# A change to a kernel

A Trainium2 kernel in raw Bass for eight cores. Each change is traced through the code before it is run; then its result is given, and at the end why.

## The inputs

From the reference program:

~~~python
kernel_name = 'mk_sandwich_d1_jaxref_r8_811da1'
~~~

The reference program's inputs, by name, type and shape, before any split over the cores:

~~~text
L0_attn_x: float32 [4, 1024, 128]
L0_attn_w_attn: float32 [384, 128]
L0_attn_b_attn: float32 [384]
L0_attn_w_proj: float32 [128, 128]
L0_attn_b_proj: float32 [128]
L0_attn_w_assign: float32 [64, 128]
L0_ffn_ln1_g: float32 [128]
L0_ffn_ln1_b: float32 [128]
L0_ffn_w_qkv: float32 [128, 384]
L0_ffn_b_qkv: float32 [384]
L0_ffn_w_o: float32 [128, 128]
L0_ffn_b_o: float32 [128]
L0_ffn_ln2_g: float32 [128]
L0_ffn_ln2_b: float32 [128]
L0_ffn_gate_w: float32 [128, 8]
L0_ffn_gate_b: float32 [8]
L0_ffn_W1: float32 [8, 128, 512]
L0_ffn_b1: float32 [8, 512]
L0_ffn_W2: float32 [8, 512, 128]
L0_ffn_b2: float32 [8, 128]
~~~

## The kernel

This version passes the check below. Parts that the changes do not touch are left out, as marked.

~~~python
import struct
from typing import Callable
from dataclasses import dataclass
import concourse.bass as bass
from concourse import mybir
from contextlib import ExitStack
P = 128
B, T, C = 4, 1024, 128
CORES = 8
OWN = B * T // CORES
H, D = 16, 8
HG, J = 4, 4
NT, NOWN = T // P, OWN // P
NCL, GS = 64, 32
NTPC = T // NCL
NCPG = GS // NTPC
NG = T // GS
E, DFF = 8, 512
FC = DFF // P
TK = T + NCL
PARTS = 3
PAIRS = [(1, 3), (1, 2), (1, 1), (2, 1), (3, 1), (2, 2)]
ROWS = len(PAIRS) * D
KROWS = ROWS + PARTS
MASKS = 64
MAX0, MAX1 = MASKS + ROWS, MASKS + KROWS
NOCT = P // NTPC
KSPAN = (NG // 2 - 1) * NCPG + GS
TABS = 8 + GS + 2 * KSPAN + NCL + NOCT
HW = 32
SCALE = float(D) ** -0.5
EPS = 1e-5
NEG = -1e30
TWO_ONES = struct.unpack("f", struct.pack("I", 0x3F803F80))[0]
fp32 = mybir.dt.float32
bf16 = mybir.dt.bfloat16
ALU = mybir.AluOpType
ACT = mybir.ActivationFunctionType
AX = mybir.AxisListType
LN_AND_EXP = 6
def over(ap, n, axis=1):
    a = ap.unsqueeze(axis)
    s = list(a.shape)
    s[axis] = n
    return a.broadcast_to(s)
class Chain:
    def __init__(self, eng, sem, n=0):
        self.eng, self.sem, self.n = eng, sem, n
    def __call__(self, ins):
        self.n += 1
        ins.then_inc(self.sem, 1)
        self.eng.wait_ge(self.sem, self.n)
class Buffers:
    pass
def program(nc, A, out):
    ctx = ExitStack()
    v = Buffers()
    with ctx:
        def sb(name, shape, dt=fp32):
            return ctx.enter_context(nc.sbuf_tensor(name, shape, dt))
        v.sem = lambda name: ctx.enter_context(nc.semaphore(name))
        dram = lambda name, shape: nc.dram_tensor(name, shape, bf16, kind="Internal").ap()
# ... lines 63 to 66 left out
        v.ps = ctx.enter_context(nc.psum_tensor("ps", [P, 8, 512], fp32))
# ... lines 68 to 71 left out
        v.hT = sb("hT", [P, T])
# ... lines 73 to 80 left out
        def carve(n):
            place[0] += n
            return work[:, place[0] - n:place[0]]
# ... lines 84 to 92 left out
        v.wp, v.wo = sb("wp", [P, C]), sb("wo", [P, C])
        v.bprow, v.borow = sb("bprow", [P, C]), sb("borow", [P, C])
# ... lines 95 to 97 left out
        v.QF2, v.QR2, v.KF2, v.KR2 = (sb(n, [P, 512]) for n in ("QF2", "QR2", "KF2", "KR2"))
        v.Qp2, v.Kp2 = (sb(n, [P, PARTS, 512], bf16) for n in ("Qp2", "Kp2"))
# ... lines 100 to 104 left out
        def table(n):
            place[0] += n
            return tabs[:, place[0] - n:place[0]]
        v.tabs = tabs
        v.cols, v.qtab, v.ktab, v.ctab, v.ind = (table(n) for n in (8, GS, 2 * KSPAN, NCL, NOCT))
        (v.BQ1, v.BK1, v.BQ2, v.BK2, v.G1, v.B1, v.G2, v.B2) = range(8)
# ... lines 111 to 125 left out
        v.Y = v.was
# ... lines 127 to 137 left out
        v.stored_q2, v.stored_k2 = v.sem("query_parts2_stored"), [v.sem(f"key_parts2_half{h}_stored") for h in range(2)]
# ... lines 139 to 145 left out
            def _(sp):
                for stage in stages:
                    stage.sync(sp)
            @block.scalar
            def _(act):
                for stage in stages:
                    stage.scalar(act)
            @block.gpsimd
            def _(pool):
                for stage in stages:
                    stage.gpsimd(pool)
            @block.vector
            def _(dve):
                for stage in stages:
                    stage.vector(dve)
            @block.tensor
            def _(pe):
                for stage in stages:
                    stage.tensor(pe)
# ... lines 165 to 171 left out
def nothing(eng):
    pass
def row_stats(dve, chain, v, src, n):
    for t in range(n):
        last = dve.bn_stats(v.stat[:, t, :], src(t))
    chain(last)
    for t in range(n):
        last = dve.bn_aggr(v.mv[:, t, :], v.stat[:, t, :])
    return last
def bank(v, i, n=2):
    return v.ps[:, i:i + n, :].rearrange("p a n -> p (a n)")
def keep_busy(pe, v, i, n):
    for _ in range(n):
        pe.matmul(v.ps[:, i, :], v.fill[:, 0:P], v.fill[:, :], start=True, stop=True)
def sliding(ap, at, n, step, width):
    a = ap[:, at:at + width]
    return bass.AP(a.tensor, a.offset, [a.ap[0], [step, n], [1, width]])
def inverse_root(act, logged, n, log, out, variance, eps, scale=1.0):
    act.activation(log, variance, ACT.Ln, bias=eps[:, 0:1], scale=scale).then_inc(logged, 1)
    act.wait_ge(logged, n)
    return act.activation(out, log, ACT.Exp, scale=-0.5)
def prepare1(A, v):
    S = {n: v.sem(f"p1_{n}") for n in (
# ... lines 195 to 199 left out
    KC = v.KF[:, T:TK]
# ... lines 201 to 217 left out
    def store(eng, n):
        for a in range(PARTS):
            eng.wait_ge(ready["q", a], n + 1)
            store_part(eng, v.q1_dram[n], 0, a, v.Qp[:, a, cols(n)]).then_inc(v.q_stored[n], 16)
            eng.wait_ge(ready["k", a], n + 1)
            store_part(eng, v.k1_dram[n], 1, a, v.Kp[:, a, cols(n)]).then_inc(v.k_stored[n], 16)
    def copy_query_masks(act, g):
        first = 0 if g else 1
        act.activation(v.Qst[0:MASKS, 0, g, first:J], over(v.Qst[0:MASKS, 0, 0, 0, :], J - first), ACT.Copy)
    def copy_key_masks(act, g):
        first = 0 if g else 1
        act.activation(v.Kst[0:MASKS, g, first:J].bitcast(fp32), over(v.Kst[0:MASKS, 0, 0, :].bitcast(fp32), J - first),
                       ACT.Copy).then_inc(v.masked0, 1)
    def scalar(act):
        v.load_tables(act)
        for n in range(2):
            act.wait_ge(S["aggr"], n + 1)
            inverse_root(act, S["log"], n + 1, v.small[:, 0, n * 4:n * 4 + 4], v.small[:, 1, n * 4:n * 4 + 4],
                         v.mv[:, n * 4:n * 4 + 4, 1], v.eps).then_inc(S["root"], 1)
            act.wait_ge(S["turned"], n + 1)
            act.activation(v.hT[:, cols(n)], v.ps[:, n, :], ACT.Copy).then_inc(S["hT"], 1)
            if n == 0:
                act.dma_start(v.Qst[0:MASKS, 1].rearrange("p g j n -> p (g j) n"), over(qm[:, cols(1)], H)).then_inc(v.masked, 16)
        act.wait_ge(v.mask_loaded, 32)
        copy_query_masks(act, 0)
        for n in range(2):
            act.wait_ge(S["qf"], n + 1)
            act.activation(v.Qp[:, 0, cols(n)], v.QF[:, cols(n)], ACT.Copy).then_inc(ready["q", 0], 1)
            act.wait_ge(S["kf"], n + 1)
            act.activation(v.Kp[:, 0, cols(n)], v.KF[:, cols(n)], ACT.Copy).then_inc(ready["k", 0], 1)
            if n == 0:
                act.wait_ge(S["shifted"], 1)
                act.activation(v.wT[:, :], v.sm[:, :], ACT.Exp).then_inc(S["ex"], 1)
                copy_key_masks(act, 0)
            else:
                act.wait_ge(S["cx_ps"], 1)
                act.activation(v.cxT[:, :].rearrange("p (a c) -> p a c", a=2), over(v.ps[:, 1, 0:NCL], 2), ACT.Copy)\
                   .then_inc(S["cx"], 1)
            act.wait_ge(S["qr"], n + 1)
            act.activation(v.Qp[:, 1, cols(n)], v.QR[:, cols(n)], ACT.Copy).then_inc(ready["q", 1], 1)
            act.wait_ge(S["kr"], n + 1)
            act.activation(v.Kp[:, 1, cols(n)], v.KR[:, cols(n)], ACT.Copy).then_inc(ready["k", 1], 1)
        for a in range(PARTS):
            act.wait_ge(v.kc_ready, a + 1)
# ... lines 262 to 270 left out
    def gpsimd(pool):
        chain = Chain(pool, S["const"])
        chain(pool.memset(v.Vst[:, :, :, D:HW], 0.0))
        chain(pool.memset(v.Vcl[:, :, :], 0.0))
        chain(pool.memset(v.Vst[:, :, :, D:D + 1], 1.0))
        chain(pool.memset(v.Vcl[0:64, :, D:D + 1], 1.0))
        chain(pool.memset(v.Vcl[64:P, :, HW + D:HW + D + 1], 1.0))
        pool.wait_ge(S["values"], 1)
    def vector(dve):
        chain = Chain(dve, S["chain"])
# ... lines 281 to 283 left out
        for n in range(2):
# ... lines 285 to 289 left out
            for t in half:
                last = dve.bn_aggr(v.mv[:, t, :], v.stat[:, t, :])
            last.then_inc(S["aggr"], 1)
            dve.wait_ge(S["root"], n + 1)
            for t in half:
                dve.tensor_scalar(v.XN[:, t, :], v.X[:, t, :], v.mv[:, t, 0:1], v.small[:, 1, t:t + 1],
                                  ALU.subtract, ALU.mult).then_inc(S["norm"], 1)
        dve.wait_ge(S["was"], 16)
        dve.wait_ge(S["norm"], NT)
        chain(dve.tensor_tensor(v.was[:, :, :], v.was[:, :, :], v.XN[:, :, :], ALU.mult))
        dve.tensor_reduce(v.lg[:, :], v.was[:, :, :], AX.X, ALU.add).then_inc(S["lg"], 1)
        def value_q(n):
            dve.wait_ge(S["q_ps"], n + 1)
            dve.scalar_tensor_tensor(grouped(v.QF[:, cols(n)]), grouped(v.ps[:, 2 + n, :]), v.cols[:, v.BQ1:v.BQ1 + 1],
                                     over(v.qtab, NG // 2), ALU.add, ALU.mult).then_inc(S["qf"], 1)
        def value_k(n):
            dve.wait_ge(S["k_ps"], n + 1)
            dve.scalar_tensor_tensor(grouped(v.KF[:, cols(n)]), grouped(v.ps[:, 4 + n, :]), v.cols[:, v.BK1:v.BK1 + 1],
                                     sliding(v.ktab, n * KSPAN, NG // 2, NCPG, GS), ALU.add, ALU.mult).then_inc(S["kf"], 1)
        def rest_q(n):
            dve.wait_ge(ready["q", 0], n + 1)
            dve.wait_ge(S["qf"], n + 1)
            dve.tensor_tensor(v.QR[:, cols(n)], v.QF[:, cols(n)], v.Qp[:, 0, cols(n)], ALU.subtract).then_inc(S["qr"], 1)
        def rest_k(n):
            dve.wait_ge(ready["k", 0], n + 1)
            dve.wait_ge(S["kf"], n + 1)
            dve.tensor_tensor(v.KR[:, cols(n)], v.KF[:, cols(n)], v.Kp[:, 0, cols(n)], ALU.subtract).then_inc(S["kr"], 1)
        def last_q(n):
            dve.wait_ge(ready["q", 1], n + 1)
            dve.wait_ge(S["qr"], n + 1)
            dve.tensor_tensor(v.Qp[:, 2, cols(n)], v.QR[:, cols(n)], v.Qp[:, 1, cols(n)], ALU.subtract)\
               .then_inc(ready["q", 2], 1)
        def last_k(n):
            dve.wait_ge(ready["k", 1], n + 1)
            dve.wait_ge(S["kr"], n + 1)
            dve.tensor_tensor(v.Kp[:, 2, cols(n)], v.KR[:, cols(n)], v.Kp[:, 1, cols(n)], ALU.subtract)\
               .then_inc(ready["k", 2], 1)
# ... lines 327 to 374 left out
    def tensor(pe):
# ... lines 376 to 378 left out
        for n in range(2):
            for t in range(n * 4, n * 4 + 4):
                pe.wait_ge(S["norm"], t + 1)
                last = pe.transpose(v.ps[:, n, t % 4 * C:t % 4 * C + C], v.XN[:, t, :], v.ident[:, :])
            last.then_inc(S["turned"], 1)
# ... lines 384 to 386 left out
            pe.wait_ge(S["w1"], 16)
            pe.wait_ge(S["hT"], n + 1)
            pe.matmul(v.ps[:, 2 + n, :], v.w1[:, 0:C], v.hT[:, cols(n)], start=True, stop=True).then_inc(S["q_ps"], 1)
            pe.matmul(v.ps[:, 4 + n, :], v.w1[:, C:2 * C], v.hT[:, cols(n)], start=True, stop=True).then_inc(S["k_ps"], 1)
        for t in range(NT):
            last = pe.matmul(v.ps[:, 6 + t // 4, t % 4 * C:t % 4 * C + C], v.hT[:, t * P:t * P + P],
# ... lines 393 to 400 left out
        last.then_inc(S["cx_ps"], 1)
        pe.wait_ge(S["kf"], 1)
        pe.wait_ge(S["cx"], 1)
        pe.matmul(v.ps[:, 4, 0:NCL], v.w1[:, C:2 * C], v.cxT[:, 0:NCL], start=True, stop=True)
        pe.matmul(v.ps[:, 4, P:2 * P], v.cxT[:, :], v.w1[:, 2 * C:3 * C], start=True, stop=True).then_inc(S["ck"], 1)
        pe.wait_ge(S["qf"], 2)
        keep_busy(pe, v, 3, 36)
    return Stage(sync, scalar, gpsimd, vector, tensor)
STACKED = slice(MASKS, MASKS + ROWS)
STACKED_MAXIMA = [slice(64 * i + ROWS, 64 * i + KROWS) for i in range(2)]
def head_rows(dram, gs):
    return dram[gs.start * J * D:gs.stop * J * D].rearrange("(j d) i n -> (d i) j n", d=D)
def load_queries(eng, v, h, gs):
    eng.dma_start(v.Qst[STACKED, h, gs].rearrange("p g j n -> p (g j) n"), head_rows(v.q1_dram[h], gs))\
        .then_inc(v.stacked1[gs.start], 16)
def load_keys(eng, v, h, gs):
    eng.dma_start(v.Kst[STACKED, gs, :, h * 512:h * 512 + 512].rearrange("p g j n -> p (g j) n"), head_rows(v.k1_dram[h], gs))\
        .then_inc(v.stacked1[gs.start], 16)
def load_clusters(eng, v):
    eng.dma_start(v.Kst[STACKED, :, :, T:TK].rearrange("p g j n -> p (g j) n"), head_rows(v.c1_dram, slice(0, HG)))\
        .then_inc(v.c_loaded, 16)
def store_part(eng, dram, side, a, src):
    at = [i for i, pair in enumerate(PAIRS) if pair[side] == a + 1]
    step = at[1] - at[0] if len(at) > 1 else 1
    return eng.dma_start(dram[:, at[0]:at[-1] + 1:step, :], over(src, len(at)))
def late_loads(A, v):
    return [(v.bvrow[:, 1, :], A["b_v2"].partition_broadcast(P)), (v.w2[:, :], A["w_qkv2"]),
            (v.wp[:, :], A["w_proj"]), (v.wo[:, :], A["w_o"]),
            (v.bprow[:, :], A["b_proj"].partition_broadcast(P)), (v.borow[:, :], A["b_o"].partition_broadcast(P)),
            (v.gw[:, :], A["gate_w"]),
            (v.gbrow[:, :], A["gate_b"].partition_broadcast(P)), (v.iota[:, :], A["c_iota"]),
            (v.b1T[:, :, :], A["b1T"]), (v.b2b[:, :, :].rearrange("p e c -> p (e c)"), A["b2"].partition_broadcast(P))]
def expert_loads(A, v):
    return [(v.W1[:, :, :], A["W1"].rearrange("e p f -> p e f")),
            (v.W2[:, :, :, :].rearrange("p e f c -> p (e f) c"), A["W2"].rearrange("e (f p) c -> p (e f) c", p=P))]
def attend1(A, v, prepare):
    S = {n: v.sem(f"a1_{n}") for n in (
        "s1_full", "s1_free", "chain", "split", "turn", "mt", "rows0", "rows1", "s2_full", "exp", "av", "osb",
        "over", "normed")}
    UNITS = 2 * HG
    QU = T // 2
    TILES = QU // P
    M = J * TILES
    PIECES = TILES
    CHUNKS = 2 + TILES
    START = PIECES + 4
    TURN_AFTER, LAST_TURN_AFTER = 2, 1
    CLUSTERS = 2
    OVER_AFTER = 1
    LAG = 3
    RING = len(v.ring)
    SLOTS = 2
    place = lambda u: (u % HG, u // HG)
    AHEAD = 3
    PREPARE_AT = {29: 0, 31: 1, 34: 2, 37: 3, 40: 4, 42: 5, 44: 6, 46: 7}
    ONE_SLOT = 28
    def order():
        steps, waiting, due = [], [], []
        pieces = 0
        def look_ahead(want, c=0):
            nonlocal pieces
            while pieces < min(want, UNITS * PIECES):
                steps.append(("piece", pieces // PIECES, pieces % PIECES))
                pieces += 1
                if pieces == PIECES:
                    steps.append(("turn", 0, 0))
                elif pieces % PIECES == TURN_AFTER and pieces > 2 * PIECES:
                    steps.append(("turn", pieces // PIECES - 1, 0))
                if pieces == UNITS * PIECES:
                    due.append((c + LAST_TURN_AFTER, "turn", UNITS - 1, 0))
        def values(n):
            for w in waiting[:n]:
                steps.append(("av", *w))
                if w[1] == CHUNKS - 1:
                    steps.append(("copy", w[0], 0))
                    due.append((w[0] * CHUNKS + w[1] + LAG + OVER_AFTER, "over", w[0], 0))
            del waiting[:n]
        look_ahead(START)
        for c in range(UNITS * CHUNKS):
            steps.append(("chunk", c // CHUNKS, c % CHUNKS))
            waiting.append((c // CHUNKS, c % CHUNKS))
            look_ahead(2 * PIECES + 2 + (c + 1) * PIECES // CHUNKS, c)
            if len(waiting) >= LAG and (waiting[0][1] or len(waiting) > LAG):
                values(1 if waiting[0][1] else CLUSTERS)
            for event in sorted(due):
                if event[0] <= c:
                    due.remove(event)
                    steps.append(event[1:])
            if c in PREPARE_AT:
                steps.append(("prepare", 0, PREPARE_AT[c]))
        values(len(waiting))
        steps.extend(event[1:] for event in sorted(due))
        return steps
    STEPS = order()
# ... lines 495 to 499 left out
    def free_slot(pe, n):
        if n >= 2:
            pe.wait_ge(S["s1_free"], n - 1 if n <= ONE_SLOT else n)
        return slot(n)
    def sync(sp):
# ... lines 505 to 537 left out
    def spare_bank(pe, turned, overs):
        for sem, n in (("mt", turned), ("normed", overs)):
            if n:
                pe.wait_ge(S[sem], n)
    def tensor(pe):
        n1 = n2 = turned = overs = 0
        preparing = prepare.tensor(pe)
        for kind, u, k in STEPS:
# ... lines 546 to 549 left out
            Q, K = v.Qst[0:MAX1, h, g], v.Kst[0:MAX1, g]
# ... lines 551 to 616 left out
    def vector(dve):
        chain = Chain(dve, S["chain"])
        n1 = 0
        preparing = prepare.vector(dve)
        for kind, u, k in STEPS:
            if kind == "prepare":
                next(preparing)
                continue
            s = u % SLOTS
            if kind == "piece":
                if k == 0 and u >= SLOTS:
                    dve.wait_ge(S["turn"], u - SLOTS + 1)
                dve.wait_ge(S["s1_full"], n1 + 1)
                banks = slot(n1)
                dve.tensor_reduce(v.Mneg[s][:, :].rearrange("p (j t) -> p j t", j=J)[:, :, k],
                                  banks[:, :, 0:2 * (P + NCL)].rearrange("p a (j n) -> p a j n", j=2),
                                  AX.X, ALU.max, negate=True).then_inc(S["s1_free"], 1)
                n1 += 1
                if k == PIECES - 1:
                    m, r = v.Mneg[s][:, 0:M], v.Mres[s][:, 0:M]
                    part = [v.Mpart[s][:, a * M:a * M + M] for a in range(PARTS)]
                    dve.wait_ge(S["s1_free"], n1)
                    chain(dve.tensor_copy(part[0], m))
                    chain(dve.tensor_tensor(r, m, part[0], ALU.subtract))
                    chain(dve.tensor_copy(part[1], r))
                    dve.tensor_tensor(part[2], r, part[1], ALU.subtract).then_inc(S["split"], 1)
            elif kind == "turn":
                if u >= SLOTS:
                    dve.wait_ge(S[f"rows{s}"], 16 * (u // SLOTS))
                dve.wait_ge(S["turn"], u + 1)
                dve.tensor_copy(v.MT[s][0:PARTS * M, :], v.ps[0:PARTS * M, 7, 0:P // 2].bitcast(bf16))\
                   .then_inc(S["mt"], 1)
            elif kind == "over":
                g, h = place(u)
                dve.wait_ge(S["over"], u + 1)
                heads = v.ps[:, 7, 0:QU].rearrange("p (t j r) -> p t j r", t=TILES, j=J)
                chain(dve.reciprocal(v.rec[:, 0:M], v.ps[:, 7, 0:QU].rearrange("p (n r) -> p n r", r=HW)[:, :, D]))
                att = v.XN[:, h * TILES:h * TILES + TILES, g * J * D:(g + 1) * J * D]
                dve.tensor_tensor(att.rearrange("p t (j d) -> p t j d", j=J), heads[:, :, :, 0:D],
                                  over(v.rec[:, 0:M].rearrange("p (t j) -> p t j", j=J), D, 3), ALU.mult)\
                   .then_inc(S["normed"], 1)
    def scalar(act):
        n = 0
        preparing = prepare.scalar(act)
        for kind, u, k in STEPS:
# ... lines 662 to 669 left out
                n += 1
            elif kind == "copy":
                act.wait_ge(S["av"], (u + 1) * CHUNKS)
                if u >= 2:
                    act.wait_ge(S["over"], u - 1)
                act.activation(v.Osb[u % 2][:, 0:QU], v.ps[:, 6, 0:QU], ACT.Copy).then_inc(S["osb"], 1)
    return Stage(sync, scalar, prepare.gpsimd, vector, tensor)
def attend2(A, v, first, prepare):
    S = {n: v.sem(f"a2_{n}") for n in (
        "slot_full", "slot_free", "chain", "chain_pool", "joined", "split", "rows0", "rows1", "s2_full", "exp", "av", "osb")}
    cuts = [(128, 128, 128, 128)] + [(256, 256)] * (HG - 2) + [(256, 128, 128)]
    spans = [(g, sum(cuts[g][:i]), cuts[g][i]) for g in range(HG) for i in range(len(cuts[g]))]
    UNITS = len(spans)
    tiles = lambda u: spans[u][2] // P
    keys = lambda u: 512 // spans[u][2]
    by_head = lambda g: max(cuts[g]) == P
    def halves_of(u):
        g, q0, nq = spans[u]
        return v.Mhalf[:, :, g, q0 // P * 4:(q0 + nq) // P * 4]
    def stack(u):
        g, q0, nq = spans[u]
        if by_head(g):
            return v.Q2[:, g].rearrange("p (j n) -> p j n", j=2)[:, :, q0:q0 + nq]
        return v.Q2[:, g, 2 * q0:2 * q0 + 2 * nq].rearrange("p (j n) -> p j n", j=2)
    loads_of = lambda g: 16 * 2 * (1 + (1 if by_head(g) else len(cuts[g])))
    steps_of = lambda u: NT // keys(u) * 2
    pieces_of = lambda u: tiles(u) * 2 * 2
    EARLY = 14
    PREPARE_AT = {0: (0, 1), 1: (2,), 2: (3,), 3: (4,), 4: (5,), 5: (6,), 7: (7,)}
    LEAD, TURN_LEAD = 6, 3
    TURN_AFTER, OVER_AFTER = 3, 1
    LAG, GROUP = 2, 2
    RING, BANKS = len(v.ring), 3
    SLOTS = 2
    def order():
        steps, waiting, due = [], [], []
        pieces = [(u, k) for u in range(UNITS) for k in range(0, pieces_of(u), 2)][:EARLY]
        pieces += [(u, k) for u in range(UNITS) for k in range(pieces_of(u)) if (u, k) not in pieces]
        ready = [pieces.index((u, pieces_of(u) - 1)) + 1 for u in range(UNITS)]
        fills = [(u, k) for u in range(UNITS) for k in range(steps_of(u))]
        done = 0
        start = [sum(steps_of(w) for w in range(u)) for u in range(UNITS)]
        want = [max(ready[u] for u in range(UNITS) if max(0, start[u] - LEAD) <= c)
                for c in range(len(fills))]
        for c in reversed(range(len(fills) - 1)):
            want[c] = max(want[c], want[c + 1] - 1 - (c < 16 and c % 2))
        def look_ahead(want):
            nonlocal done
            while done < min(want, len(pieces)):
                u, k = pieces[done]
                for part in PREPARE_AT.get(done, ()):
                    steps.append(("prepare", 0, part))
                steps.append(("piece", u, k))
                done += 1
                if k == pieces_of(u) - 1:
                    due.append((done + TURN_AFTER - (u == 0), "turn", u, 0))
                for event in sorted(due):
                    if event[0] <= done:
                        due.remove(event)
                        steps.append(event[1:])
        overs = []
        for c, (u, k) in enumerate(fills):
            look_ahead(want[c])
            for event in sorted(due):
                if start[event[2]] <= c + TURN_LEAD:
                    due.remove(event)
                    steps.append(event[1:])
            steps.append(("fill", u, k))
            waiting.append((u, k))
            if len(waiting) >= LAG + GROUP or c == len(fills) - 1:
                while len(waiting) >= (LAG + GROUP if c < len(fills) - 1 else 1):
                    for w in waiting[:GROUP]:
                        assert w[0] == waiting[0][0]
                    steps.append(("av", waiting[0][0], waiting[0][1] // GROUP))
                    last = waiting[GROUP - 1]
                    del waiting[:GROUP]
                    if last[1] == steps_of(last[0]) - 1:
                        steps.append(("copy", last[0], 0))
                        overs.append((c + OVER_AFTER, last[0]))
            for at, w in list(overs):
                if at <= c:
                    overs.remove((at, w))
                    steps.append(("over", w, 0))
        steps.extend(("over", w, 0) for at, w in overs)
        return steps
    STEPS = order()
# ... lines 756 to 759 left out
    def sync(sp):
        halves = [(i, slice(64 * i, 64 * i + ROWS)) for i in range(2)]
        def queries(g):
            for i, rows in halves:
                src = head_rows(v.q2_dram, slice(g, g + 1))[:, i::2, :]
                if by_head(g):
                    sp.dma_start(v.Q2[rows, g].rearrange("p (j n) -> p j n", j=2), src).then_inc(v.stacked2[0][g], 16)
                else:
                    for u in range(UNITS):
                        if spans[u][0] == g:
                            q0, nq = spans[u][1:]
                            sp.dma_start(stack(u)[rows, :, :], src[:, :, q0:q0 + nq]).then_inc(v.stacked2[0][g], 16)
        def keys_of(g, h):
            for i, rows in halves:
                sp.dma_start(v.K2[:, g][rows, :, h * 512:h * 512 + 512], head_rows(v.k2_dram[h], slice(g, g + 1))[:, i::2, :])\
                    .then_inc(v.stacked2[h][g], 16)
        sp.wait_ge(v.stored_q2, 16 * PARTS)
        sp.wait_ge(v.stored_k2[0], 16 * PARTS)
        for g in range(HG):
            queries(g)
            keys_of(g, 0)
        prepare.sync(sp)
        sp.wait_ge(v.stored_k2[1], 16 * PARTS)
        for g in range(HG):
            keys_of(g, 1)
        sp.wait_ge(v.attended1, v.n_attended1[1])
        sent = [0, 0]
        for u in range(UNITS):
            g, q0, nq = spans[u]
            R = PARTS * 2 * tiles(u)
# ... lines 790 to 801 left out
    def tensor(pe):
        n1 = n2 = groups = 0
        def free_slot():
            if n1 >= 2:
                pe.wait_ge(S["slot_free"], n1 - 1)
            return slot(n1)
        preparing = prepare.tensor(pe)
        for kind, u, k in STEPS:
# ... lines 810 to 813 left out
            Q, K = stack(u), v.K2[:, g]
            if kind == "piece":
                t, jp, half = k // 4, k // 2 % 2, k % 2
                if k < 2:
                    pe.wait_ge(v.stacked2[half][g], 32 if half else loads_of(g))
                    pe.wait_ge(v.rows2_set, 64)
                if n1 < 2:
# ... lines 821 to 829 left out
            elif kind == "turn":
                R = PARTS * 4 * tiles(u)
# ... lines 832 to 871 left out
    def vector(dve):
        chain = Chain(dve, S["chain"])
        n1 = 0
        preparing = prepare.vector(dve)
        for kind, u, k in STEPS:
            if kind == "prepare":
                next(preparing)
            s = u % SLOTS
            g, q0, nq = spans[u]
            if kind not in ("piece", "turn", "over"):
                continue
            banks = slot(n1)
            n1 += 1
            if kind == "piece":
                t, jp, half = k // 4, k // 2 % 2, k % 2
                dve.wait_ge(S["slot_full"], n1)
                highest = halves_of(u)[:, half].rearrange("p (i j t) -> p i j t", i=2, j=2)[:, :, jp, t]
                dve.tensor_reduce(highest, banks, AX.X, ALU.max, negate=True).then_inc(S["slot_free"], 1)
                if k == pieces_of(u) - 1:
                    M = 4 * tiles(u)
                    dve.wait_ge(S["slot_free"], n1)
                    if u >= SLOTS:
                        dve.wait_ge(S["split"], u - SLOTS + 1)
                    dve.tensor_tensor(v.Mneg[s][:, 0:M], halves_of(u)[:, 0], halves_of(u)[:, 1], ALU.min)\
                       .then_inc(S["joined"], 1)
            elif kind == "turn":
                R = PARTS * 4 * tiles(u)
                if u >= SLOTS:
                    dve.wait_ge(S[f"rows{s}"], rows_in(u - SLOTS))
                dve.wait_ge(S["slot_full"], n1)
                dve.tensor_copy(v.MT[s][0:R, :], banks[0:R, 0, 0:P // 2].bitcast(bf16)).then_inc(S["slot_free"], 1)
            elif kind == "over":
                M = J * tiles(u)
                dve.wait_ge(S["slot_full"], n1)
                o = banks[:, 0, 0:nq]
                heads = o.rearrange("p (t j r) -> p t j r", t=tiles(u), j=J)
                if u:
                    dve.wait_ge(S["slot_free"], normed[u - 1])
                chain(dve.reciprocal(v.rec[:, 0:M], o.rearrange("p (n r) -> p n r", r=HW)[:, :, D]))
                t0 = q0 // P
                att = v.XN[:, t0:t0 + tiles(u), g * J * D:(g + 1) * J * D]
                dve.tensor_tensor(att.rearrange("p t (j d) -> p t j d", j=J), heads[:, :, :, 0:D],
                                  over(v.rec[:, 0:M].rearrange("p (t j) -> p t j", j=J), D, 3), ALU.mult)\
                   .then_inc(S["slot_free"], 1)
    def gpsimd(pool):
        prepare.gpsimd(pool)
        chain = Chain(pool, S["chain_pool"])
# ... lines 919 to 930 left out
    def scalar(act):
        n = groups = 0
        preparing = prepare.scalar(act)
        for kind, u, k in STEPS:
            if kind == "prepare":
                next(preparing)
            elif kind == "fill":
                act.wait_ge(S["s2_full"], n // 2 + 1)
                for i in range(2):
                    if n >= RING:
                        act.wait_ge(S["av"], (n - RING) // 4 + 1)
                    act.activation(v.ring[n % RING][:, :], v.ps[:, 4 + n % BANKS, :], ACT.Exp, scale=SCALE)\
                       .then_inc(S["exp"], 1)
                    n += 1
            elif kind == "av":
                groups += 1
            elif kind == "copy":
                nq = spans[u][2]
                act.wait_ge(S["av"], groups)
                if u >= 2:
                    act.wait_ge(S["slot_free"], normed[u - 2])
                act.activation(v.Osb[u % 2][:, 0:nq], v.ps[:, 7, 0:nq], ACT.Copy).then_inc(S["osb"], 1)
    return Stage(sync, scalar, gpsimd, vector, tensor)
def project(pe, v, t, w):
    return pe.matmul(v.ps[:, t, 0:C], v.hT[:, t * P:t * P + P], w[:, :], start=True, stop=True)
class Prepare2:
    NAMES = ("att_turned", "att", "y_ps", "y", "chain", "aggr", "log", "root", "norm", "turned", "hT", "q_ps", "k_ps", "v_ps",
             "qf", "kf", "q1", "k1", "qr", "kr", "q2", "k2", "q3", "k3", "z", "values")
    PER_HALF = {"y": 4, "chain": 3, "aggr": 2, "log": 3, "root": 2, "norm": 4}
    def __init__(self, v, n, S):
        self.v, self.n, self.S = v, n, S
        self.done, self.n_done = S["values"], n + 1
        self.tiles = range(n * 4, n * 4 + 4)
        self.cols = slice(n * 512, n * 512 + 512)
        self.at, self.y_at, self.q_at, self.k_at, self.v_at = ((2, 3, 3, 2, 3), (4, 5, 5, 6, 7))[n]
        self.small = lambda k: v.small[:, k, n * 4:n * 4 + 4]
        self.col = lambda k: v.cols[:, k:k + 1]
    def wait(self, eng, name, n):
        eng.wait_ge(self.S[name], n + self.n * self.PER_HALF.get(name, 1))
    def tensor(self, pe):
        v, S, n, tiles = self.v, self.S, self.n, self.tiles
        tile_at = lambda b, t: v.ps[:, b, t % 4 * C:t % 4 * C + C]
        pe.wait_ge(v.late, v.n_late)
        pe.wait_ge(v.attended1, v.n_attended1[n])
        pe.wait_ge(v.pieces1, v.n_pieces1[n])
        for t in tiles:
            last = pe.transpose(tile_at(self.at, t), v.XN[:, t, :], v.ident[:, :])
        last.then_inc(S["att_turned"], 1)
        yield
        self.wait(pe, "att", 1)
        for t in tiles:
            last = pe.matmul(tile_at(self.y_at, t), v.hT[:, t * P:t * P + P], v.wp[:, :], start=True, stop=True)
        last.then_inc(S["y_ps"], 1)
        yield
        yield
        yield
        for t in tiles:
            self.wait(pe, "norm", t % 4 + 1)
            last = pe.transpose(tile_at(self.at, t), v.XN[:, t, :], v.ident[:, :])
        last.then_inc(S["turned"], 1)
        yield
        self.wait(pe, "hT", 1)
        if n == 0:
            pe.matmul(v.ps[:, self.q_at, :], v.w2[:, 0:C], v.hT[:, self.cols], start=True, stop=True).then_inc(S["q_ps"], 1)
        pe.matmul(v.ps[:, self.k_at, :], v.w2[:, C:2 * C], v.hT[:, self.cols], start=True, stop=True).then_inc(S["k_ps"], 1)
        yield
        if n == 0:
            self.wait(pe, "qf", 1)
        for t in tiles:
            last = pe.matmul(tile_at(self.v_at, t), v.hT[:, t * P:t * P + P], v.w2[:, 2 * C:3 * C], start=True, stop=True)
        last.then_inc(S["v_ps"], 1)
        yield
        yield
    def scalar(self, act):
        v, S, n = self.v, self.S, self.n
        self.wait(act, "att_turned", 1)
        act.activation(v.hT[:, self.cols], v.ps[:, self.at, :], ACT.Copy).then_inc(S["att"], 1)
        yield
        yield
        variance = v.mv[:, n * 4:n * 4 + 4, 1]
        self.wait(act, "aggr", 1)
        inverse_root(act, S["log"], 1 + 3 * n, self.small(0), self.small(1), variance, v.eps).then_inc(S["root"], 1)
        yield
        self.wait(act, "aggr", 2)
        act.activation(self.small(4), variance, ACT.Ln, bias=v.eps[:, 0:1]).then_inc(S["log"], 1)
        act.activation(self.small(5), variance, ACT.Ln, bias=v.eps2[:, 0:1], scale=1.0 + EPS).then_inc(S["log"], 1)
        self.wait(act, "log", 3)
        act.activation(v.small[:, 2:4, n * 4:n * 4 + 4], v.small[:, 4:6, n * 4:n * 4 + 4], ACT.Exp, scale=-0.5).then_inc(S["root"], 1)
        yield
        self.wait(act, "turned", 1)
        act.activation(v.hT[:, self.cols], v.ps[:, self.at, :], ACT.Identity, bias=self.col(v.B1), scale=self.col(v.G1))\
           .then_inc(S["hT"], 1)
        yield
        for a, rest, whole in ((0, v.QF2, v.KF2), (1, v.QR2, v.KR2)):
            if n == 0:
                self.wait(act, "qr" if a else "qf", 1)
                act.activation(v.Qp2[:, a, :], rest[:, :], ACT.Copy).then_inc(S[f"q{a + 1}"], 1)
            self.wait(act, "kr" if a else "kf", 1)
            if n:
                act.wait_ge(v.stored_k2[0], 16 * PARTS)
            act.activation(v.Kp2[:, a, :], whole[:, :], ACT.Copy).then_inc(S[f"k{a + 1}"], 1)
            yield
        yield
    def vector(self, dve):
        v, S, n, tiles = self.v, self.S, self.n, self.tiles
        chain = Chain(dve, S["chain"], n * self.PER_HALF["chain"])
        rstd, rz, rr = (self.small(k) for k in (1, 2, 3))
        mean = lambda t: v.mv[:, t, 0:1]
        def spreads():
            for t in tiles:
                last = dve.bn_aggr(v.mv[:, t, :], v.stat[:, t, :])
            last.then_inc(S["aggr"], 1)
        yield
        dve.wait_ge(v.late, v.n_late)
        self.wait(dve, "y_ps", 1)
        for t in tiles:
            dve.tensor_tensor(v.Y[:, t, :], v.ps[:, self.y_at, t % 4 * C:t % 4 * C + C], v.bprow[:, :], ALU.add).then_inc(S["y"], 1)
            if t % 4:
                self.wait(dve, "y", t % 4)
                dve.bn_stats(v.stat[:, t - 1, :], v.Y[:, t - 1, :])
        self.wait(dve, "y", 4)
        chain(dve.bn_stats(v.stat[:, tiles[-1], :], v.Y[:, tiles[-1], :]))
        spreads()
        yield
        self.wait(dve, "root", 1)
        for t in tiles:
            last = dve.scalar_tensor_tensor(v.X[:, t, :], v.Y[:, t, :], rstd[:, t % 4:t % 4 + 1], v.X[:, t, :], ALU.mult, ALU.add)
        chain(last)
        if n == 0:
            self.wait(dve, "aggr", 1)
            dve.tensor_tensor(v.shift1[:, 0:NOWN], v.mv[:, 0:NOWN, 0], rstd, ALU.mult).then_inc(S["z"], 1)
        for t in tiles:
            last = dve.bn_stats(v.stat[:, t, :], v.X[:, t, :])
        chain(last)
        if n == 0:
            self.wait(dve, "z", 1)
        spreads()
        yield
        self.wait(dve, "root", 2)
        for t in tiles:
            dve.tensor_scalar(v.XN[:, t, :], v.X[:, t, :], mean(t), rr[:, t % 4:t % 4 + 1], ALU.subtract, ALU.mult)\
               .then_inc(S["norm"], 1)
        yield
        if n == 0:
# ... lines 1075 to 1077 left out
        if n == 0:
            self.wait(dve, "q_ps", 1)
            dve.tensor_scalar(v.QF2[:, :], v.ps[:, self.q_at, :], self.col(v.BQ2), None, ALU.add).then_inc(S["qf"], 1)
        self.wait(dve, "k_ps", 1)
        dve.tensor_scalar(v.KF2[:, :], v.ps[:, self.k_at, :], self.col(v.BK2), None, ALU.add).then_inc(S["kf"], 1)
        yield
        if n == 0:
            self.wait(dve, "q1", 1)
            self.wait(dve, "qf", 1)
            dve.tensor_tensor(v.QR2[:, :], v.QF2[:, :], v.Qp2[:, 0, :], ALU.subtract).then_inc(S["qr"], 1)
        self.wait(dve, "k1", 1)
        self.wait(dve, "kf", 1)
        dve.tensor_tensor(v.KR2[:, :], v.KF2[:, :], v.Kp2[:, 0, :], ALU.subtract).then_inc(S["kr"], 1)
        self.wait(dve, "v_ps", 1)
        dve.tensor_tensor(v.Vst[:, tiles[0]:tiles[-1] + 1, :, 0:D], v.ps[:, self.v_at, :].rearrange("p (t h d) -> p t h d", t=4, h=H),
                          over(v.bvrow[:, 1, :].rearrange("p (h d) -> p h d", h=H), 4), ALU.add).then_inc(S["values"], 1)
        yield
        if n == 0:
            self.wait(dve, "q2", 1)
            self.wait(dve, "qr", 1)
            dve.tensor_tensor(v.Qp2[:, 2, :], v.QR2[:, :], v.Qp2[:, 1, :], ALU.subtract).then_inc(S["q3"], 1)
        self.wait(dve, "k2", 1)
        self.wait(dve, "kr", 1)
        dve.tensor_tensor(v.Kp2[:, 2, :], v.KR2[:, :], v.Kp2[:, 1, :], ALU.subtract).then_inc(S["k3"], 1)
        yield
    def gpsimd(self, pool):
        v, S = self.v, self.S
        if self.n == 0:
            self.wait(pool, "z", 1 + NOWN)
            pool.wait_ge(v.late, v.n_late)
            pool.tensor_tensor(v.Z[:, :, :], v.Z[:, :, :], over(v.borow[:, :], NOWN), ALU.add)
    def sync(self, sp):
        v, S, n = self.v, self.S, self.n
        for a in range(PARTS):
            if n == 0:
                self.wait(sp, f"q{a + 1}", 1)
                store_part(sp, v.q2_dram, 0, a, v.Qp2[:, a, :]).then_inc(v.stored_q2, 16)
            self.wait(sp, f"k{a + 1}", 1)
            store_part(sp, v.k2_dram[n], 1, a, v.Kp2[:, a, :]).then_inc(v.stored_k2[n], 16)
def route(v):
    S = {n: v.sem(f"r_{n}") for n in (
        "att_turned", "att", "y_ps", "chain", "aggr", "log", "root", "norm", "turned", "hT", "added")}
    log, rstd = v.small[:, 0, 0:NOWN], v.small[:, 1, 0:NOWN]
    col = lambda k: v.cols[:, k:k + 1]
    v.routed = S["hT"]
    def tensor(pe):
        pe.wait_ge(v.attended2, v.n_attended2)
        for t in range(NOWN):
            last = pe.transpose(v.ps[:, 4, t * C:t * C + C], v.XN[:, t, :], v.ident[:, :])
        last.then_inc(S["att_turned"], 1)
        pe.wait_ge(S["att"], 1)
        for t in range(NOWN):
            project(pe, v, t, v.wo).then_inc(S["y_ps"], 1)
        for t in range(NOWN):
            pe.wait_ge(S["norm"], t + 1)
            last = pe.transpose(v.ps[:, 5, t * C:t * C + C], v.XN[:, t, :], v.ident[:, :])
        last.then_inc(S["turned"], 1)
    def scalar(act):
        act.wait_ge(S["att_turned"], 1)
        act.activation(v.hT[:, 0:OWN], v.ps[:, 4, :], ACT.Copy).then_inc(S["att"], 1)
        act.wait_ge(S["aggr"], 1)
        inverse_root(act, S["log"], 1, log, rstd, v.mv[:, 0:NOWN, 1], v.eps).then_inc(S["root"], 1)
        act.wait_ge(S["turned"], 1)
        act.activation(v.hT[:, 0:OWN], v.ps[:, 5, :], ACT.Identity, bias=col(v.B2), scale=col(v.G2))\
           .then_inc(S["hT"], 1)
    def vector(dve):
        chain = Chain(dve, S["chain"])
        for t in range(NOWN):
            dve.wait_ge(S["y_ps"], t + 1)
            dve.tensor_tensor(v.Z[:, t, :], v.Z[:, t, :], v.ps[:, t, 0:C], ALU.add).then_inc(S["added"], 1)
            if t >= 1:
                dve.wait_ge(S["added"], t)
                dve.bn_stats(v.stat[:, t - 1, :], v.Z[:, t - 1, :])
        dve.wait_ge(S["added"], NOWN)
        chain(dve.bn_stats(v.stat[:, NOWN - 1, :], v.Z[:, NOWN - 1, :]))
        for t in range(NOWN):
            last = dve.bn_aggr(v.mv[:, t, :], v.stat[:, t, :])
        last.then_inc(S["aggr"], 1)
        dve.wait_ge(S["root"], 1)
        for t in range(NOWN):
            dve.tensor_scalar(v.XN[:, t, :], v.Z[:, t, :], v.mv[:, t, 0:1], rstd[:, t:t + 1],
                              ALU.subtract, ALU.mult).then_inc(S["norm"], 1)
    return Stage(nothing, scalar, nothing, vector, tensor)
def experts(v, out):
    S = {n: v.sem(f"e_{n}") for n in (
        "lg_ps", "chain", "delta", "ex", "hid_ps", "relu", "out_ps", "out_tile", "added", "tile", "aggr", "log", "root", "fin",
        "stored")}
    log, rstd = v.small[:, 0, 0:NOWN], v.small[:, 1, 0:NOWN]
    def out_bank(e, t):
        return 4 + e % 2 if e < E - 1 else (5, 6, 7, 4)[t]
# ... lines 1168 to 1170 left out
        def hidden(e):
            for f in range(FC):
                if e:
                    pe.wait_ge(S["relu"], (e - 1) * FC + f + 1)
                pe.matmul(v.ps[:, f, :], v.W1[:, e, f * P:f * P + P], v.hT[:, 0:OWN], start=True, stop=True)\
                  .then_inc(S["hid_ps"], 1)
# ... lines 1177 to 1198 left out
    def scalar(act):
# ... lines 1200 to 1209 left out
        for t in range(NOWN):
            act.wait_ge(S["aggr"], t + 1)
            inverse_root(act, S["log"], t + 1, log[:, t:t + 1], rstd[:, t:t + 1], v.mv[:, t, 1:2], v.eps).then_inc(S["root"], 1)
    def vector(dve):
        chain = Chain(dve, S["chain"])
        def finish(t):
            dve.wait_ge(S["root"], t + 1)
            chain(dve.tensor_scalar(v.Z[:, t, :], v.Z[:, t, :], v.mv[:, t, 0:1], rstd[:, t:t + 1],
                                    ALU.subtract, ALU.mult))
            dve.scalar_tensor_tensor(v.Z[:, t, :], v.X[:, t, :], v.shift1[:, t:t + 1], v.Z[:, t, :],
                                     ALU.subtract, ALU.add).then_inc(S["fin"], 1)
        L, hit1, first1, L2, hit2, first2 = (v.GL[:, k, :, :] for k in range(6))
        m1, m2, i1, delta, ex, den, i2 = (v.red[:, k, :] for k in range(7))
        iota = over(v.iota[:, :], NOWN)
        dve.wait_ge(S["lg_ps"], 1)
        chain(dve.tensor_tensor(L, v.ps[:, 6, 0:NOWN * E].rearrange("p (t e) -> p t e", t=NOWN),
                                over(v.gbrow[:, :], NOWN), ALU.add))
        chain(dve.tensor_reduce(m1, L, AX.X, ALU.max))
        chain(dve.tensor_tensor(hit1, L, over(m1, E, 2), ALU.is_equal))
        chain(dve.scalar_tensor_tensor(first1, hit1, -float(E), iota, ALU.mult, ALU.add))
        chain(dve.tensor_reduce(i1, first1, AX.X, ALU.min))
        chain(dve.tensor_tensor(hit1, first1, over(i1, E, 2), ALU.is_equal))
        chain(dve.scalar_tensor_tensor(L2, hit1, -3.0e38, L, ALU.mult, ALU.add))
        chain(dve.tensor_reduce(m2, L2, AX.X, ALU.max))
        dve.tensor_tensor(delta, m2, m1, ALU.subtract).then_inc(S["delta"], 1)
        chain(dve.tensor_tensor(hit2, L2, over(m2, E, 2), ALU.is_equal))
        chain(dve.scalar_tensor_tensor(first2, hit2, -float(E), iota, ALU.mult, ALU.add))
        chain(dve.tensor_reduce(i2, first2, AX.X, ALU.min))
        chain(dve.tensor_tensor(hit2, first2, over(i2, E, 2), ALU.is_equal))
        dve.wait_ge(S["ex"], 1)
        chain(dve.tensor_scalar(den, ex, 1.0, None, ALU.add))
        chain(dve.reciprocal(m1, den))
        chain(dve.tensor_tensor(first2, hit2, over(ex, E, 2), ALU.mult))
        chain(dve.tensor_tensor(first1, first2, hit1, ALU.add))
        chain(dve.tensor_tensor(v.EW[:, :, :], first1, over(m1, E, 2), ALU.mult))
        def add_b2(e):
            for t in range(NOWN):
                last = dve.scalar_tensor_tensor(v.Z[:, t, :], v.b2b[:, e, :], v.EW[:, t, e:e + 1], v.Z[:, t, :],
                                                ALU.mult, ALU.add)
            chain(last)
        add_b2(0)
        for e in range(E):
            if e + 1 < E:
                add_b2(e + 1)
            for t in range(NOWN):
                if e == E - 1 and t < NOWN - 1:
                    dve.wait_ge(S["out_tile"], t + 1)
                else:
                    dve.wait_ge(S["out_ps"], e + 1)
                last = dve.scalar_tensor_tensor(v.Z[:, t, :], v.ps[:, out_bank(e, t), t * C:t * C + C],
                                                v.EW[:, t, e:e + 1], v.Z[:, t, :], ALU.mult, ALU.add)
                if e == E - 1:
                    last.then_inc(S["tile"], 1)
                    dve.wait_ge(S["tile"], t + 1)
                    chain(dve.bn_stats(v.stat[:, t, :], v.Z[:, t, :]))
                    dve.bn_aggr(v.mv[:, t, :], v.stat[:, t, :]).then_inc(S["aggr"], 1)
                    if t >= 1:
                        finish(t - 1)
            if e < E - 1:
                last.then_inc(S["added"], 1)
                dve.wait_ge(S["added"], e + 1)
        finish(NOWN - 1)
    def sync(sp):
        for t in range(NOWN):
            sp.wait_ge(S["fin"], t + 1)
            sp.dma_start(out[t * P:t * P + P, :], v.Z[:, t, :]).then_inc(S["stored"], 16)
        sp.wait_ge(S["stored"], 16 * NOWN)
    return Stage(sync, scalar, nothing, vector, tensor)
def constants(half):
# ... lines 1279 to 1281 left out
    def table(pos):
        ang = np.asarray(pos, f)[:, None] * div
        s = np.stack([np.sin(ang), np.cos(ang)], axis=-1).reshape(len(pos), D).astype(f)
        a = np.stack([s[:, :D // 2], s[:, D // 2:]], axis=-1).reshape(len(pos), D)
        return np.ascontiguousarray(np.tile(a, (1, H)).T)
# ... lines 1287 to 1296 left out
    return {
# ... lines 1298 to 1301 left out
        "c_iota": np.tile(np.arange(E, dtype=f), (P, 1)),
# ... lines 1303 to 1307 left out
def kernel(**inputs):
# ... lines 1309 to 1324 left out
    for core in range(CORES):
# ... lines 1326 to 1333 left out
    A = {n[3:]: nc.dram_tensor(n, x.shape, mybir.dt.from_np(x.dtype), kind="ExternalInput").ap()
         for n, x in maps[0].items()}
    out = nc.dram_tensor("out_dram", (OWN, C), fp32, kind="ExternalOutput").ap()
# ... lines 1337 to 1340 left out
~~~

## The check

Each version is built for the chip and then run in the instruction-level simulator with its race detector on. The run must end, and the outputs must be finite and agree with the reference within bounds. A version can fail by a data race, a semaphore race, a deadlock, NaN or inf, wrong values, a read of memory that it has not written, or a refusal by the build. The simulator fills memory that was never written with NaN and refuses most reads of bytes that still belong to an earlier tile.

## Change 1, to the kernel above

~~~diff
--- before.py
+++ after.py
@@ -452,7 +452,7 @@
     SLOTS = 2
     place = lambda u: (u % HG, u // HG)
     AHEAD = 3
-    PREPARE_AT = {29: 0, 31: 1, 34: 2, 37: 3, 40: 4, 42: 5, 44: 6, 46: 7}
+    PREPARE_AT = {29: 0, 33: 1, 35: 2, 38: 3, 40: 4, 42: 5, 44: 6, 46: 7}
     ONE_SLOT = 28
     def order():
         steps, waiting, due = [], [], []
@@ -694,8 +694,8 @@
     loads_of = lambda g: 16 * 2 * (1 + (1 if by_head(g) else len(cuts[g])))
     steps_of = lambda u: NT // keys(u) * 2
     pieces_of = lambda u: tiles(u) * 2 * 2
-    EARLY = 14
-    PREPARE_AT = {0: (0, 1), 1: (2,), 2: (3,), 3: (4,), 4: (5,), 5: (6,), 7: (7,)}
+    EARLY = 10
+    PREPARE_AT = {0: (0, 1), 1: (2,), 2: (3,), 3: (4,), 4: (5,), 5: (6,), 6: (7,)}
     LEAD, TURN_LEAD = 6, 3
     TURN_AFTER, OVER_AFTER = 3, 1
     LAG, GROUP = 2, 2
@@ -956,7 +956,7 @@
 class Prepare2:
     NAMES = ("att_turned", "att", "y_ps", "y", "chain", "aggr", "log", "root", "norm", "turned", "hT", "q_ps", "k_ps", "v_ps",
              "qf", "kf", "q1", "k1", "qr", "kr", "q2", "k2", "q3", "k3", "z", "values")
-    PER_HALF = {"y": 4, "chain": 3, "aggr": 2, "log": 3, "root": 2, "norm": 4}
+    PER_HALF = {"y": 4, "y_ps": 4, "chain": 3, "aggr": 2, "log": 3, "root": 2, "norm": 4}
     def __init__(self, v, n, S):
         self.v, self.n, self.S = v, n, S
         self.done, self.n_done = S["values"], n + 1
@@ -979,8 +979,7 @@
         yield
         self.wait(pe, "att", 1)
         for t in tiles:
-            last = pe.matmul(tile_at(self.y_at, t), v.hT[:, t * P:t * P + P], v.wp[:, :], start=True, stop=True)
-        last.then_inc(S["y_ps"], 1)
+            pe.matmul(tile_at(self.y_at, t), v.hT[:, t * P:t * P + P], v.wp[:, :], start=True, stop=True).then_inc(S["y_ps"], 1)
         yield
         yield
         yield
@@ -996,6 +995,7 @@
         yield
         if n == 0:
             self.wait(pe, "qf", 1)
+            self.wait(pe, "q1", 1)
         for t in tiles:
             last = pe.matmul(tile_at(self.v_at, t), v.hT[:, t * P:t * P + P], v.w2[:, 2 * C:3 * C], start=True, stop=True)
         last.then_inc(S["v_ps"], 1)
@@ -1021,15 +1021,20 @@
         act.activation(v.hT[:, self.cols], v.ps[:, self.at, :], ACT.Identity, bias=self.col(v.B1), scale=self.col(v.G1))\
            .then_inc(S["hT"], 1)
         yield
-        for a, rest, whole in ((0, v.QF2, v.KF2), (1, v.QR2, v.KR2)):
-            if n == 0:
-                self.wait(act, "qr" if a else "qf", 1)
-                act.activation(v.Qp2[:, a, :], rest[:, :], ACT.Copy).then_inc(S[f"q{a + 1}"], 1)
-            self.wait(act, "kr" if a else "kf", 1)
-            if n:
-                act.wait_ge(v.stored_k2[0], 16 * PARTS)
-            act.activation(v.Kp2[:, a, :], whole[:, :], ACT.Copy).then_inc(S[f"k{a + 1}"], 1)
-            yield
+        if n == 0:
+            self.wait(act, "q_ps", 1)
+            act.activation(v.Qp2[:, 0, :], v.ps[:, self.q_at, :], ACT.Identity, bias=self.col(v.BQ2)).then_inc(S["q1"], 1)
+        self.wait(act, "k_ps", 1)
+        if n:
+            act.wait_ge(v.stored_k2[0], 16 * PARTS)
+        act.activation(v.Kp2[:, 0, :], v.ps[:, self.k_at, :], ACT.Identity, bias=self.col(v.BK2)).then_inc(S["k1"], 1)
+        yield
+        if n == 0:
+            self.wait(act, "qr", 1)
+            act.activation(v.Qp2[:, 1, :], v.QR2[:, :], ACT.Copy).then_inc(S["q2"], 1)
+        self.wait(act, "kr", 1)
+        act.activation(v.Kp2[:, 1, :], v.KR2[:, :], ACT.Copy).then_inc(S["k2"], 1)
+        yield
         yield
     def vector(self, dve):
         v, S, n, tiles = self.v, self.S, self.n, self.tiles
@@ -1042,8 +1047,8 @@
             last.then_inc(S["aggr"], 1)
         yield
         dve.wait_ge(v.late, v.n_late)
-        self.wait(dve, "y_ps", 1)
         for t in tiles:
+            self.wait(dve, "y_ps", t % 4 + 1)
             dve.tensor_tensor(v.Y[:, t, :], v.ps[:, self.y_at, t % 4 * C:t % 4 * C + C], v.bprow[:, :], ALU.add).then_inc(S["y"], 1)
             if t % 4:
                 self.wait(dve, "y", t % 4)
~~~

### Trace

1. Hunks in order.
 - attend1 `PREPARE_AT`: parts 1, 2, 3 move from chunks 31, 34, 37 to 33, 35, 38.
 - attend2: `EARLY` goes from 14 to 10, and part 7 moves from piece 7 to piece 6.
 - `PER_HALF` gains `"y_ps": 4`.
 - `Prepare2.tensor`: each of the four y matmuls now increments `y_ps`; they write bank `y_at`.
 - `Prepare2.tensor` part 6: PE also waits `q1` when n is 0, before writing bank `v_at`.
 - `Prepare2.scalar`: the first bf16 parts of Q and K come from PSUM banks `q_at` and `k_at` with biases `BQ2`, `BK2`, instead of from `QF2`, `KF2`.
 - `Prepare2.vector`: the single `y_ps` wait becomes one wait per tile, inside the loop.

2. attend1 schedule. UNITS is 8, CHUNKS is 2+4 = 6, so c runs 0 to 47, and every key (29, 33, 35, 38, 40, 42, 44, 46) is reached, in increasing part order. Part 0 waits `attended1`; the last over of half 0 (u=3) is due at 3*6+5+3+1 = 27, before 29. All three compute engines walk the same `STEPS`, so part 1 still follows part 0 on each. Pieces end when 10+(c+1)*4//6 reaches 32, at c=32. Later placement of parts 1 to 3 gives bank 3 up no earlier than before. No cycle arises here.

3. attend2 schedule. Unit spans: four of 128 in g0, two of 256 in g1 and g2, three in g3, so 11 units. The first 10 even pieces are u0 to u3 (2 each) and u4 k=0,2. Index 10 is (0,1), the first odd half; it waits `v.stacked2[1][0]` at 32, whose data come from Prepare2 half 1. Part 7 is emitted before piece 6, so all parts precede index 10. ready[0] is 12, hence want[0] is at least 12 and the first fill (banks 4 to 6) comes after every prepare part. Could a unit lose its k=0 wait? u5 k=0 is now appended in order before u5 k=1, so the list still holds each pair once. The order closes without a deadlock.

4. `y_ps` counting. Half 0: increments reach 1, 2, 3, 4; DVE waits t%4+1 = 1, 2, 3, 4. Half 1: the offset is 4, so waits are 5, 6, 7, 8 against increments 5 to 8. PE is the only printed incrementer. MATMULs complete in program order, as the Trainium skill's TensorE page states, so value k means tile k-1 is written. Lines 1075 to 1077 are left out and not judged. The byte-level dependency is right.

5. Banks behind those counts. `self.at, self.y_at, self.q_at, self.k_at, self.v_at = ((2, 3, 3, 2, 3), (4, 5, 5, 6, 7))[n]` gives y_at 3 and 5. `tile_at = lambda b, t: v.ps[:, b, t % 4 * C:t % 4 * C + C]` puts all four tiles in one 512-column bank: 0:128, 128:256, 256:384, 384:512, over all 128 partitions.
 Half 0, first trip: PE issues matmul t=0 to bank 3 and increments to 1, then issues t=1 to bank 3 with no wait between. DVE passes `self.wait(dve, "y_ps", 1)` and its `tensor_tensor` reads `v.ps[:, 3, 0:128]`.
 Is there any order between that read and PE's write of 128:256? PE waits only `att` before the loop, and DVE's `y` increment is not waited for by PE there. Middle trip: DVE reads 128:256 after value 2 while PE may write 256:384 or 384:512. Last trip: after value 4 PE has finished this bank, so only the first three reads are exposed.
 Before the change, `last.then_inc(S["y_ps"], 1)` held DVE until all four writes were complete, and that protection is removed.
 The Trainium skill's PSUM page says that a TensorE write and a VectorE read of the same bank and quadrant at once raise a collision, even at disjoint columns, and asks for guards by bank. The suspicion stands: the accesses are unordered and in one bank.
 Half 1 repeats this in bank 5. By contrast, `project` writes `v.ps[:, t, 0:C]`, one bank per tile, when `route` uses a per-tile `y_ps`.

6. ACT reading `q_at` and `k_at`. DVE waits `q_ps`, then reads bank 3 into `QF2`; ACT waits the same `q_ps` and reads bank 3 into `Qp2[:, 0]`. Neither waits for the other. For K, both read bank 2 (half 0) or bank 6 (half 1) after `k_ps`. The bytes are only read, so values do not depend on order; yet the PSUM page counts two readers on different engines in one bank and quadrant as a collision too. This is a second unordered bank pair, weaker as a memory race because neither side writes.

7. Operand legality and values. `ACT.Identity` with a per-partition SBUF bias is already used for `hT`; PSUM fp32 in and bf16 SBUF out are allowed. fma(x, 1, bias) rounds once, like the DVE add. Then `QR2 = QF2 - Qp2[:, 0]` waits both `q1` and `qf`, and `KR2` waits `k1` and `kf`. The values are sound.

8. Bank reuse after the new readers. The PE v matmul for n=0 writes bank 3 after `qf` and `q1`, so both q readers are finished. Bank 2 is read by ACT for `k1`; DVE waits `k1` before it issues the `values` increment, so `values` implies that the read is over. The waits of later users on `values` stand in left-out lines. In half 1, v goes to bank 7, apart from 5 and 6. The reuse that is printed is covered.

9. Removed ACT waits. `kf` is no longer needed by ACT because it does not read `KF2`. For n=1, `stored_k2[0] >= 48` remains ahead of `Kp2[:, 0]`, and the later `Kp2[:, 1]` write comes behind it on ACT's strict FIFO queue. DVE's half-1 `KR2` write waits the half-1 `k1`, issued after that 48, which required `k2` and `k3` of half 0, so the old `KR2` reader is done. No overwrite is found.

10. Weighing. Schedules, counts, operands and values hold. The fault met first is the y pipeline of half 0: PE writes tiles 1 to 3 of bank 3 while DVE reads tiles 0 to 2 of it, with no ordering either way. The shared ACT/DVE reads of banks 3, 2 and 6 come after it. The columns are disjoint, so a byte-only detector would let it through; a bank-aware one reports it. The forecast is a data race in the form of a PSUM bank conflict.

Verdict before the run: it fails with a data race (chance of passing: 36 in 100).

### Result

The version failed with a data race.

~~~text
PsumBankConflict: PSUM bank conflict (core 0): DVE READ(ps) and the earlier PE WRITE(ps) both use PSUM bank 3, partitions 0-31, and nothing orders them: the earlier instruction is PE instruction #578 and engine DVE is only synchronized with PE instructions through #575.
Prior Instruction I-2689 :  PE Matmult out=[dt.float32@ps_set+1920:[[4096, 128], [1, 128]]] in=[dt.float32@wp_set:[[128, 128], [1, 128]], dt.float32@hT_set+384:[[1024, 128], [1, 128]]] start_tensor_calc=True stop_tensor_calc=True tile_size=(128, 128) tile_position=(0, 0)  update:S[p2_y_ps]++1
Current Instruction I-1336 : DVE TensorTensor wait:S[p2_y_ps]>=1 out=[dt.float32@was_set:[[1024, 128], [1, 128]]] in=[dt.float32@ps_set+1536:[[4096, 128], [1, 128]], dt.float32@bprow_set:[[128, 128], [1, 128]]] op=AluOpType.add  update:S[p2_y]++1
~~~

## Trying a fix

Step 5 found this: PE #578 writes bank 3 at +1920, tile 3, while the DVE add at `p2_y_ps>=1` reads tile 0 at +1536, synchronized only through #575. DVE must wait for all four writes. Step 6's unordered ACT/DVE bank reads need ordering too.

~~~diff
--- before.py
+++ after.py
@@ -1048,6 +1048,6 @@
         yield
         dve.wait_ge(v.late, v.n_late)
+        self.wait(dve, "y_ps", 4)
         for t in tiles:
-            self.wait(dve, "y_ps", t % 4 + 1)
             dve.tensor_tensor(v.Y[:, t, :], v.ps[:, self.y_at, t % 4 * C:t % 4 * C + C], v.bprow[:, :], ALU.add).then_inc(S["y"], 1)
             if t % 4:
@@ -1083,6 +1083,8 @@
         if n == 0:
             self.wait(dve, "q_ps", 1)
+            self.wait(dve, "q1", 1)
             dve.tensor_scalar(v.QF2[:, :], v.ps[:, self.q_at, :], self.col(v.BQ2), None, ALU.add).then_inc(S["qf"], 1)
         self.wait(dve, "k_ps", 1)
+        self.wait(dve, "k1", 1)
         dve.tensor_scalar(v.KF2[:, :], v.ps[:, self.k_at, :], self.col(v.BK2), None, ALU.add).then_inc(S["kf"], 1)
         yield
~~~

Waiting for 4, or 8 in half 1, puts every y write of the bank before the first DVE read. ACT then reads the Q and K banks before DVE, so `qf` and `kf` also imply that ACT's reads are over. ACT's part 5 needs PE results and older stores, not DVE's part 5, so no cycle appears. The remaining risk is a bank reuse or an ordering in left-out lines under the moved schedules. Chance of passing: 80 in 100.

The patched version passed the check.

The pass confirms that a wait for 4, or 8 in half 1, ends the reported conflict; the patched version was not run on a chip. It cures the fault but gives up the overlap of DVE's adds with PE's y matmuls, so the per-tile increments no longer serve a per-tile wait. The `q1` and `k1` waits serialize ACT's and DVE's bank reads, as the bank rule asks. No run tested them alone. PE's own `q1` wait is now implied by `qf`.

## Why change 1 failed

The deciding rule comes from the Trainium skill's PSUM page: engines must be kept apart by bank × quadrant, not by address. Before the change, the single increment on `last` held DVE until all four writes were done.

A chip is exposed too, whenever the two accesses overlap in time: the page measures a TensorE write against a VectorE read in one bank and quadrant as `PSUM_COLLISION`, status 1004, with wrong read data, disjoint columns included.

The trace in hindsight. Step 5 decided it and holds. Step 2's remarks on bank 3 and cycles rest partly on left-out slot lines and the left-out part of attend1's `scalar`; the patched version's pass bears them out for its own order of events. The failing run settles half 0 only. The bank 5 repeat in half 1 and step 6's ACT/DVE reads of banks 3, 2 and 6 never came to a report: the patched version orders them all, so its pass does not show whether the detector would have reported them.

To carry over. When one increment after a group of matmuls is split into one per matmul, check whether the outputs share a PSUM bank and a 32-partition quadrant: a per-tile wait frees the reader while PE may still write that bank and quadrant, even at other columns.
